# A change to a kernel

A Trainium2 kernel in raw Bass. Each change is traced through the code before it is run; then its result is given, and at the end why.

## The inputs

From the reference program:

~~~python
kernel_name = 'mk_hybrid_d1_jaxref_r8_64bb93'
~~~

The reference program's inputs, by name, type and shape:

~~~text
L0_attn_a_x: float32 [8, 512, 128]
L0_attn_a_Wq: float32 [128, 128]
L0_attn_a_Wk: float32 [128, 128]
L0_attn_a_Wv: float32 [128, 128]
L0_attn_a_Wb: float32 [16, 128]
L0_attn_a_Wo: float32 [128, 128]
L0_attn_a_conv_q: float32 [128, 4]
L0_attn_a_conv_k: float32 [128, 4]
L0_attn_a_conv_v: float32 [128, 4]
L0_attn_a_o_norm_w: float32 [8]
L0_attn_b_Wq: float32 [128, 128]
L0_attn_b_Wk: float32 [128, 128]
L0_attn_b_Wv: float32 [128, 128]
L0_attn_b_Wo: float32 [128, 128]
L0_attn_b_bo: float32 [128]
L0_ffn_Wg: float32 [128, 8]
L0_ffn_W1: float32 [8, 128, 256]
L0_ffn_W2: float32 [8, 256, 128]
~~~

## The kernel

This version passes the check below. Parts that the changes do not touch are left out, as marked.

~~~python
from contextlib import ExitStack
import concourse.bass as bass
from concourse import mybir
F32 = mybir.dt.float32
F32R = mybir.dt.float32r
I32 = mybir.dt.int32
ALU = mybir.AluOpType
ACT = mybir.ActivationFunctionType
AX_X = mybir.AxisListType.X
B, L, D = 8, 512, 128
H, HD = 16, 8
KC = 4
E, FF = 8, 256
EV = E // 2
CH = 64
NCH = L // CH
NT = B * CH
J = NT // 128
BS = 4
NB = CH // BS
O_GROUPS = ((0, 6), (6, 12), (12, NB))
PAIRS = BS * (BS - 1) // 2
FC = FF // 128
HV = HD + 1
# ... lines 25 to 42 left out
def bc(ap, axis, n):
    ap = ap.unsqueeze(axis)
    shape = list(ap.shape)
    shape[axis] = n
    return ap.to_broadcast(shape)
def build(nc, d, out):
    with ExitStack() as ctx:
# ... lines 50 to 55 left out
        causal = sb("causal", [128, CH])
        state_mask = sb("state_mask", [128, H, HV])
# ... lines 58 to 67 left out
        bo_rows = sb("bo_rows", [128, D])
        wg = sb("wg", [128, E])
        w1_h = sb("w1_h", [128, E, FF], F32R)
        w1_l = sb("w1_l", [128, E, FF], F32R)
        w2 = sb("w2", [128, E, FC, D])
        eps_ln = sb("eps_ln", [128, 1])
        eps_on = sb("eps_on", [128, 1])
        eps_l2 = sb("eps_l2", [128, 1])
        neg_l2 = sb("neg_l2", [128, 1])
        one_col = sb("one_col", [128, 1])
        x_in = sb("x_in", [128, J, D])
        bn6 = sb("bn6", [128, J, 6])
        mv = sb("mv", [128, J, 2])
        rstd = sb("rstd", [128, J])
        xn = sb("xn", [128, J, D])
        neg_mean = sb("neg_mean", [128, J])
        square_sum = sb("square_sum", [128, J])
        neg_meanf = sb("neg_meanf", [128, J])
        square_sumf = sb("square_sumf", [128, J])
        xnT_h = sb("xnT_h", [128, B, KC - 1 + CH], F32R)
        xnT_l = sb("xnT_l", [128, B, KC - 1 + CH], F32R)
        sig = sb("sig", [128, 3, NT])
        qkv = sb("qkv", [128, 3, NT])
        beta_T = sb("beta_T", [H, NT])
        squares = sb("squares", [128, J, D])
        sq = sig[:, 0:2]
        rqk = sb("rqk", [128, 2, NT])
        pin = sb("pin", [128, 2, HD, CH])
        beta_p = sb("beta_p", [128, CH])
        q_p = sb("q_p", [128, HD, CH])
        q_t = sb("q_t", [128, CH, HD])
        wv = sb("wv", [128, 2 * HD, CH])
        kk = sb("kk", [128, HD, PAIRS, NB])
# ... lines 101 to 107 stand in the diff
        hist = hist_mem[:].rearrange("p (n m d s) -> p n m d s", n=NB + 1, m=HD, d=HD)
        qk = sb("qk", [128, HD, BS, NB])
        qdot = sb("qdot", [128, BS, NB])
        group_size = max(end - first for first, end in O_GROUPS)
        oq_size = group_size * BS * HD * (HD + 1)
        oq_mem = sb("oq_mem", [128, 2 * oq_size])
        w1 = oq_mem[:, 0:E * FF].rearrange("p (e f) -> p e f", e=E)
        later_u = sb("later_u", [128, 2, group_size, HD])
        o_p = sb("o_p", [128, HD, CH])
        o_T = sb("o_T", [128, NT])
        orn = sb("orn", [128, NT])
        osq = orn
        on = sb("on", [128, NT])
        x_r = sb("x_r", [128, J, D])
        bn6f = sb("bn6f", [128, J, 6])
        mvf = sb("mvf", [128, J, 2])
        rstdf = sb("rstdf", [128, J])
        xf = sb("xf", [128, J, D])
        xfT = sb("xfT", [128, NT])
        logit = sb("logit", [128, J, E])
        lmax = sb("lmax", [128, J])
        lsub = sb("lsub", [128, J, E])
        beaten = sb("beaten", [128, J, E * E + E])
        above = beaten[:, :, 0:E * E].rearrange("p j (e f) -> p j e f", e=E)
        beside = beaten[:].rearrange("p j (b k) -> p j b k", b=EV)[:, :, :, E]
        rank = sb("rank", [128, J, E])
        chosen = sb("chosen", [128, J, E])
        pexp = sb("pexp", [128, J, E])
        pick = sb("pick", [128, J, E])
        psum = sb("psum", [128, J])
        rsum = sb("rsum", [128, J])
        gate = sb("gate", [128, J, E])
        gate_now = sb("gate_now", [128, J, E])
# ... lines 141 to 150 left out
        phi_k = sb("phi_k", [128, B, 2, CH])
        q_bd = prod_mem[:, 0:HD * NT].rearrange("p (h t) -> p h t", h=HD)
        phi_q = prod_mem[:, HD * NT:(HD + 1) * NT]
        v_bd = sb("v_bd", [128, B, NP, 2, HV])
        att_size, ktok_size, state_size = 2 * NP * 2 * CH, B * D, B * H * HV
# ... lines 156 to 159 left out
        state = sb("state", [128, B, H, HV])
        den = sb("den", [128, J, H])
        rden = sb("rden", [128, J, H])
        lin_at = [slice(oq_size + NT * k, oq_size + NT * (k + 1)) for k in range(3)]
# ... lines 164 to 173 left out
        before = sb("before", [128, 128])
# ... lines 175 to 197 left out
        gate_part = left_mem[:, 376:384].rearrange("p (s j) -> p s j", s=2)
        STEPS = max(ROOM) // TILE
        sizes = [("sel_shift", SLOTS * 2 * J * E), ("row_shift", SLOTS * 2 * J), ("past", E * STEPS), ("starts", E * E),
                 ("started", MOST_TILES * E), ("tile_row", MOST_TILES), ("tile_table", len(GROUPS) * MOST_TILES * 2),
                 ("pad_at", len(GROUPS) * E), ("tiles", 2 * E), ("first", MOST_TILES), ("expert", MOST_TILES),
                 ("offset", MOST_TILES), ("counts", E), ("shift", E)]
        low_at = {name: sum(size for _, size in sizes[:k]) for k, (name, _) in enumerate(sizes)}
        low = {name: oq_mem[:, low_at[name]:low_at[name] + size] for name, size in sizes}
        sel_shift = low["sel_shift"].rearrange("p (c e) -> p c e", e=E)
        row_shift = low["row_shift"]
        past = low["past"].rearrange("p (e k) -> p e k", e=E)
        starts = low["starts"].rearrange("p (e k) -> p e k", e=E)
        started = low["started"][0:1].rearrange("p (k e) -> p k e", e=E)
        tile_row = low["tile_row"][0:1]
        tile_table = low["tile_table"][0:1].bitcast(I32).rearrange("p (g k c) -> p g k c", g=len(GROUPS), c=2)
        tiles, starting, shift = low["tiles"][:, 0:E], low["tiles"][:, E:2 * E], low["shift"]
        pad_at = low["pad_at"][0:1].bitcast(I32).rearrange("p (g k) -> p g k", g=len(GROUPS))
        BUFFERS = 6
        ROWS_WHY = "a tile starts inside its expert's room, and a pad starts at an expert's count, which is less than the room by a tile"
        EXPERT_WHY = "a tile's expert is the number of experts, of seven, whose tiles start at or below it"
        pin_mem = pin[:].rearrange("p z d t -> p (z d t)")
        kk_mem = kk[:].rearrange("p d k n -> p (d k n)")
        part_mem = wv_part[:].rearrange("p f k n -> p (f k n)")
        even_mem = y_even[:].rearrange("p j d -> p (j d)")
        xs = [pin_mem[:, D * k:D * (k + 1)] for k in range(8)] + [even_mem[:, D * k:D * (k + 1)] for k in range(4)]
        hid_mem = hid[:].rearrange("p h f t -> p (h f t)")
        w1_tile = [(kk_mem, part_mem)[k // 3][:, FF * (k % 3):FF * (k % 3 + 1)] for k in range(4)] + [
            hid_mem[:, FF * k:FF * (k + 1)] for k in range(8)]
        wv_mem = wv[:].rearrange("p f t -> p (f t)")
        hid_tile = [wv_mem[:, 4 * TILE * k:4 * TILE * (k + 1)] for k in range(2)]
        qt_mem = (q_p[:].rearrange("p d t -> p (d t)"), q_t[:].rearrange("p t d -> p (t d)"))
        ys = [qt_mem[k // 2][:, 2 * D * (k % 2):2 * D * (k % 2 + 1)] for k in range(4)]
        xsT = [sig[:, 2, 2 * TILE * k:2 * TILE * (k + 1)] for k in range(2)]
# ... lines 231 to 238 stand in the diff
        s_beta = nc.dram_tensor("s_beta", [NCH, B, H, CH], F32, kind="Internal").ap()
        s_o = nc.dram_tensor("s_o", [B, H, HD, CH], F32, kind="Internal").ap()
        s_x = nc.dram_tensor("s_x", [NCH, 128, J * D], F32, kind="Internal").ap()
        s_xs = [nc.dram_tensor(f"s_xs{g}", [E * ROOM[g], D], F32, kind="Internal").ap() for g in range(len(GROUPS))]
        s_ys = [nc.dram_tensor(f"s_ys{g}", [TILE * TILES[g], D], F32, kind="Internal").ap()
                for g in range(len(GROUPS))]
        go, w_loaded, taps_ready = sem("go"), sem("w_loaded"), sem("taps_ready")
        pool_ready = sem("pool_ready")
        x_loaded, bn_done, mv_ready = sem("x_loaded"), sem("bn_done"), sem("mv_ready")
        rstd_log, rstd_ready, xn_ready = sem("rstd_log"), sem("rstd_ready"), sem("xn_ready")
        mean_ready, xn_centred, xn_squared = sem("mean_ready"), sem("xn_centred"), sem("xn_squared")
        meanf_ready, xf_centred, xf_squared = sem("meanf_ready"), sem("xf_centred"), sem("xf_squared")
        xn_transposed, xnT_ready, halo_kept = sem("xn_transposed"), sem("xnT_ready"), sem("halo_kept")
        xnT_rest, taps_scaled, prep_loaded = sem("xnT_rest"), sem("taps_scaled"), sem("prep_loaded")
        taps_high, taps_low, w1_split = sem("taps_high"), sem("taps_low"), sem("w1_split")
        taps_loaded = [sem(f"taps_loaded_{z}") for z in "kvq"]
        x1_loaded = sem("x1_loaded")
        first_bn, first_mv = sem("first_bn"), sem("first_mv")
        k_squared, k_norms, k_norm_max = sem("k_squared"), sem("k_norms"), sem("k_norm_max")
        k_norm_log, k_norm_ready = sem("k_norm_log"), sem("k_norm_ready")
        projected, sig_exp, sig_log = sem("projected"), sem("sig_exp"), sem("sig_log")
        sig_ready, beta_exp, beta_log = sem("sig_ready"), sem("beta_exp"), sem("beta_log")
        beta_ready, silu_ready = sem("beta_ready"), sem("silu_ready")
        squared, norms, norm_max = sem("squared"), sem("norms"), sem("norm_max")
        norm_log, norm_ready, qk_ready = sem("norm_log"), sem("norm_ready"), sem("qk_ready")
        qkv_stored, kv_loaded, q_loaded = sem("qkv_stored"), sem("kv_loaded"), sem("q_loaded")
        pre, kdot_ready, q_turned = sem("pre"), sem("kdot_ready"), sem("q_turned")
        taken, staged, step, o_part = sem("taken"), sem("staged"), sem("step"), sem("o_part")
        qk_products, qdot_ready = sem("qk_products"), sem("qdot_ready")
        oq_cleared, o_summed = sem("oq_cleared"), sem("o_summed")
        o_stored, o_loaded = sem("o_stored"), sem("o_loaded")
        o_squared, o_norms, o_log = sem("o_squared"), sem("o_norms"), sem("o_log")
        o_rnorm, on_ready, o_projected = sem("o_rnorm"), sem("on_ready"), sem("o_projected")
# ... lines 272 to 301 left out
        TAPS = [slice(KC, 2 * KC), slice(2 * KC, 3 * KC + 1), slice(0, KC)]
# ... lines 303 to 308 left out
        HALF = CH // 2
# ... lines 310 to 319 left out
        def numer_bank(c, j):
            return TB if j % 2 == 0 else MB if c else XB
# ... lines 322 to 331 left out
        def _(sp):
# ... lines 333 to 372 left out
            def pairs_in(c):
# ... lines 374 to 376 left out
                if due(last):
                    sp.wait_ge(staged, last)
# ... lines 379 to 432 left out
            def store_out(n, half):
                part = slice(J // 2 * half, J // 2 * (half + 1))
                sp.wait_ge(mixed, MIXES * (n - N1) + E + half)
                sp.dma_start(out[dense_route(n) - NCH][:, D * part.start:D * part.stop], x2[:, part].rearrange("p j d -> p (j d)")
# ... lines 437 to 667 left out
        def _(pool):
# ... lines 669 to 695 left out
            keys, values = wv[:, 0:HD], wv[:, HD:2 * HD]
            by_step = wv[:].rearrange("p f (n j) -> p f j n", j=BS)
# ... lines 698 to 700 left out
            def delta_keys(c):
                base = PRE_OPS * c
                pool.wait_ge(kv_loaded, 16 * 3 * (c + 1))
                if due(c):
                    pool.wait_ge(staged, 6 * c)
                tt(keys, pin[:, 0], bc(beta_p[:], 1, HD), ALU.mult).then_inc(pre, 1)
                pool.wait_ge(pre, base + 1)
                for i in range(BS - 1):
                    last = tt(kk[:, :, FIRST[i]:FIRST[i + 1]], by_step[:, 0:HD, i + 1:], bc(k_step[:, :, i], 2, BS - 1 - i),
                              ALU.mult)
                    last.then_inc(pre, 1)
                tt(values, pin[:, 1], bc(beta_p[:], 1, HD), ALU.mult).then_inc(pre, 1)
            def delta_solve(c):
                base = PRE_OPS * c + 2 + BS - 1
                pool.wait_ge(kdot_ready, c + 1)
                for i in range(BS - 1):
                    part = wv_part[:, :, 0:BS - 1 - i]
                    pool.wait_ge(pre, base + 2 * i)
                    tt(part, bc(by_step[:, :, i], 2, BS - 1 - i), bc(kdot[:, FIRST[i]:FIRST[i + 1]], 1, 2 * HD), ALU.mult
                       ).then_inc(pre, 1)
                    pool.wait_ge(pre, base + 2 * i + 1)
                    tt(by_step[:, :, i + 1:], by_step[:, :, i + 1:], part, ALU.subtract).then_inc(pre, 1)
            def delta_queries(c):
# ... lines 724 to 728 left out
                tt(qk[:, :, 1:3], bc(q_step[:, :, 1], 2, 2), k_step[:, :, 2:4], ALU.mult).then_inc(qk_products, 1)
                tt(qk[:, :, 3], q_step[:, :, 2], k_step[:, :, 3], ALU.mult).then_inc(qk_products, 1)
            def delta_outputs(c, g):
                first, end = O_GROUPS[g]
                n, at = slice(first, end), GROUP_OPS * (NG * c + g)
# ... lines 734 to 741 left out
                pool.wait_ge(step, 4 * (NB * c + end))
                if due(at):
                    pool.wait_ge(o_part, at)
                for i in range(2):
                    tt(later[:, i], u[:, n, :, 2 + i], bc(qdot[:, 1 + i, n], 2, HD), ALU.mult).then_inc(o_part, 1)
                for j in range(BS):
                    s_at = hist[:, first + (j > 0):end + (j > 0), :, :, BS]
                    tt(oq[:, :, j, :, 0:HD], s_at, bc(turned[:, n, j], 2, HD), ALU.mult
                       ).then_inc(o_part, 1)
                for j, k in ((0, 0), (2, 3)):
                    tt(oq[:, :, j, :, HD], u[:, n, :, k], bc(qdot[:, k, n], 2, HD), ALU.mult).then_inc(o_part, 1)
                pool.wait_ge(o_part, at + 2)
                tt(oq[:, :, 1, :, HD], later[:, 0], later[:, 1], ALU.add).then_inc(o_part, 1)
                pool.wait_ge(o_part, at + 2 + BS)
                rows = oq.rearrange("p n j m d -> p (n j m) d")
                tt(rows[:, :, HD // 2:HD], rows[:, :, 0:HD // 2], rows[:, :, HD // 2:HD], ALU.add).then_inc(o_part, 1)
            def moe_add(n, e):
# ... lines 759 to 761 left out
                tt(x_odd[:], x_odd[:], y_odd[:], ALU.add).then_inc(odd_added, 1)
            def moe_finish(n, even=x2):
# ... lines 764 to 766 left out
                tt(x_odd[:], x_odd[:], even[:], ALU.add).then_inc(odd_added, 1)
# ... lines 768 to 793 left out
            def lin_keep(c):
# ... lines 795 to 797 left out
                tt(x_keep[:], x_b[:], bc(bo_rows[:], 1, J), ALU.add).then_inc(kept, 1)
# ... lines 799 to 848 left out
        def _(act):
            def norm_centre(src, dst, neg_mean, c, mean_ready, centred):
                for j in range(J):
                    nc.scalar.activation(dst[:, j], src[:, j], ACT.Copy, scale=-1.0 / D, accum_out=neg_mean[:, j:j + 1]
# ... lines 853 to 856 left out
            def norm_rstd(dst, square_sum, rstd, own, c, centred, squared, log, ready, apart=squares):
# ... lines 858 to 862 left out
                nc.scalar.activation(rstd[:], square_sum[:], ACT.Ln, bias=eps_ln[:], scale=1.0 / D).then_inc(log, 1)
                act.wait_ge(log, c + 1)
                nc.scalar.activation(rstd[:], rstd[:], ACT.Exp, scale=-0.5).then_inc(ready, 1)
            def norm_scale(dst, rstd, c, ready, done):
                act.wait_ge(ready, c + 1)
                for j in range(J):
                    nc.scalar.activation(dst[:, j], dst[:, j], ACT.Copy, scale=rstd[:, j:j + 1]).then_inc(done, 1)
# ... lines 870 to 874 left out
                norm_rstd(xn, square_sum, rstd, c - 2, c, xn_centred, xn_squared, rstd_log, rstd_ready)
            def xn_scale(c):
                norm_scale(xn, rstd, c, rstd_ready, xn_ready)
            def prep_xn(c):
                xn_centre(c)
                xn_rstd(c)
                xn_scale(c)
            def first_lin_centre():
                act.wait_ge(xb_loaded, 16)
                act.wait_ge(xn_transposed, NCH)
                norm_centre(x_b, xn, neg_mean, NCH - 2, mean_ready, xn_centred)
            def first_lin_rstd():
                norm_rstd(xn, square_sum, rstd, NCH - 2, NCH, xn_centred, xn_squared, rstd_log, rstd_ready)
            def first_lin_scale():
                norm_scale(xn, rstd, NCH, rstd_ready, xn_ready)
            def lin_rstd(c):
                act.wait_ge(mv_ready, J * c)
                nc.scalar.activation(rstd[:], mv[:, :, 1], ACT.Ln, bias=eps_ln[:]).then_inc(rstd_log, 1)
                act.wait_ge(rstd_log, NCH + c + 1)
                nc.scalar.activation(rstd[:], rstd[:], ACT.Exp, scale=-0.5).then_inc(rstd_ready, 1)
            def delta_turn(c):
                act.wait_ge(q_loaded, 16 * (c + 1))
                if due(c):
                    act.wait_ge(o_part, NG * GROUP_OPS * c)
                nc.scalar.copy(q_t[:].rearrange("p t d -> p d t"), q_p[:]).then_inc(q_turned, 1)
            def delta_stage(c, late):
                if late:
                    if due(c):
                        act.wait_ge(step, 4 * NB * c - 1)
                else:
                    act.wait_ge(pre, PRE_OPS * (c + 1))
                    act.wait_ge(taps_low, len(TAPS))
                    if due(c):
# ... lines 908 to 917 stand in the diff
                    act.wait_ge(projected, 4 * c)
                if not first:
                    for x in (xnT_h, xnT_l):
                        nc.scalar.copy(x[:, :, 0:KC - 1], x[:, :, CH:CH + KC - 1]).then_inc(halo_kept, 1)
                    act.wait_ge(halo_kept, 2 * c)
                nc.scalar.copy(xnT_h[:, :, KC - 1:], bank[:, tb, :].rearrange("p (b t) -> p b t", b=B)
                               ).then_inc(xnT_ready, 1)
            def prep_sigmoid(c, z):
                src = bank[:, (QB, KB, QB)[z], :]
                act.wait_ge(projected, 4 * c + z + 1)
                nc.scalar.activation(sig[:, z], src, ACT.Exp, scale=-1.0).then_inc(sig_exp, 1)
                act.wait_ge(sig_exp, 3 * c + z + 1)
                nc.scalar.activation(sig[:, z], sig[:, z], ACT.Ln, bias=one_col[:]).then_inc(sig_log, 1)
                act.wait_ge(sig_log, 3 * c + z + 1)
                nc.scalar.activation(sig[:, z], sig[:, z], ACT.Exp, scale=-1.0).then_inc(sig_ready, 1)
            def prep_beta(c):
                act.wait_ge(projected, 4 * c + 4)
                if due(16 * 4 * c):
                    act.wait_ge(qkv_stored, 16 * 4 * c)
                nc.scalar.activation(beta_T[:], bank[0:H, KB, :], ACT.Exp, scale=-1.0).then_inc(beta_exp, 1)
                act.wait_ge(beta_exp, c + 1)
                nc.scalar.activation(beta_T[:], beta_T[:], ACT.Ln, bias=one_col[0:H]).then_inc(beta_log, 1)
                act.wait_ge(beta_log, c + 1)
                nc.scalar.activation(beta_T[:], beta_T[:], ACT.Exp, scale=-1.0).then_inc(beta_ready, 1)
            def prep_square(c):
                act.wait_ge(silu_ready, 3 * c + 2)
                nc.scalar.activation(sq, qkv[:, 0:2], ACT.Square).then_inc(squared, 1)
            def prep_norm(c):
                act.wait_ge(norms, c + 1)
                nc.scalar.activation(rqk[:], bank[:, QB:QB + 2, :], ACT.Relu, bias=neg_l2[:]).then_inc(norm_max, 1)
                act.wait_ge(norm_max, c + 1)
                nc.scalar.activation(rqk[:], rqk[:], ACT.Ln, bias=eps_l2[:]).then_inc(norm_log, 1)
                act.wait_ge(norm_log, c + 1)
                nc.scalar.activation(bank[:, QB:QB + 2, :], rqk[:], ACT.Exp, scale=-0.5).then_inc(norm_ready, 1)
# ... lines 952 to 954 left out
            def out_norm(c):
                act.wait_ge(o_norms, c + 1)
                nc.scalar.activation(orn[:], bank[:, MB, :], ACT.Ln, bias=eps_on[:], scale=1.0 / HD).then_inc(o_log, 1)
                act.wait_ge(o_log, c + 1)
                nc.scalar.activation(bank[:, MB, :], orn[:], ACT.Exp, scale=-0.5).then_inc(o_rnorm, 1)
            def lin_rstdf(n):
# ... lines 961 to 963 left out
                nc.scalar.activation(rstdf[:], rstdf[:], ACT.Exp, scale=-0.5).then_inc(rstdf_ready, 1)
            def moe_xfT(n):
# ... lines 966 to 968 left out
                nc.scalar.copy(xfT[:], bank[:, MB, :]).then_inc(xfT_ready, 1)
# ... lines 970 to 973 left out
            def moe_take(n):
# ... lines 975 to 978 left out
                nc.scalar.copy(gate_now[:], gate[:]).then_inc(gate_taken, 1)
            def moe_split(n):
# ... lines 981 to 983 left out
                nc.scalar.copy(xT_h[:], xfT[:]).then_inc(xT_ready, 1)
# ... lines 985 to 999 left out
            def last_xf(n):
                late, apart = xf_at[n % 2], orn[:].rearrange("p (j d) -> p j d", j=J)
                act.wait_ge(xr_ready, n + 1)
                act.wait_ge(xf_transposed, n - 1)
                norm_centre(x_late, late, neg_meanf, n, meanf_ready, xf_centred)
                norm_rstd(late, square_sumf, rstdf, n, n, xf_centred, xf_squared, rstdf_log, rstdf_ready, apart)
                norm_scale(late, rstdf, n, rstdf_ready, xf_ready)
            def moe_scale(n, e, wide=True, first=False):
# ... lines 1008 to 1020 left out
                for j in range(J):
                    last = nc.scalar.activation((x_odd if e == 1 else y_odd if e % 2 else y_even)[:, j],
                                                bank[:, y_bank(e, wide), 128 * j:128 * j + 128], ACT.Copy,
                                                scale=gate_now[:, j, e:e + 1])
                last.then_inc((even_scaled, odd_scaled)[e % 2], 1)
            def lin_xT(c):
# ... lines 1027 to 1029 left out
                nc.scalar.copy(xbT, bank[:, YB if c else KB, :]).then_inc(xnT_ready, 1)
# ... lines 1031 to 1104 left out
            def lin_heads(c, half):
                act.wait_ge(phi_ready, 3 * c + 1)
                part = slice(NT // 2 * half, NT // 2 * (half + 1))
                for h in range(HD):
                    last = nc.scalar.activation(q_bd[:, h, part], phi_q[:, part], ACT.Copy, scale=head_mask[:, h:h + 1])
                last.then_inc(qbd_ready, 1)
            def lin_v(c):
# ... lines 1112 to 1114 left out
                for par in range(2):
                    h = slice(64 * par, 64 * par + 64)
                    nc.scalar.copy(v_bd[h, :, :, par, 0:HD], bank[h, YB, :].rearrange(
                        "p (b n e) -> p b n e", b=B, n=NP)).then_inc(v_ready, 1)
            def lin_ktok(c, half):
                act.wait_ge(k_transposed, 2 * c + half + 1)
# ... lines 1121 to 1124 left out
                nc.scalar.copy(k_tok[:, 4 * half:4 * half + 4], bank[:, (YB, TB)[half], :].rearrange(
                    "p (b f) -> p b f", b=4)).then_inc(ktok_ready, 1)
            def lin_outT(c):
# ... lines 1128 to 1130 left out
                nc.scalar.copy(linT, bank[:, MB, :]).then_inc(linT_ready, 1)
            def tile_copy(p):
# ... lines 1133 to 1135 left out
                nc.scalar.copy(xsT[p % 2], bank[:, ZB + p % 2, 0:2 * TILE]).then_inc(tile_xT, 1)
# ... lines 1137 to 1141 left out
            def tile_take(p):
# ... lines 1143 to 1145 left out
                nc.scalar.copy(ys[p % len(ys)], bank[:, XB, 0:2 * D]).then_inc(tile_out, 1)
            def first_rstd(c):
# ... lines 1148 to 1152 left out
                nc.scalar.activation(rstd[:], rstd[:], ACT.Exp, scale=-0.5).then_inc(rstd_ready, 1)
            def taps_round(g):
                act.wait_ge(taps_scaled, g + 1)
                nc.scalar.copy(wtap_h[:, TAPS[g]], wtap[:, TAPS[g]]).then_inc(taps_high, 1)
            def first_sigmoid(c, r):
# ... lines 1158 to 1161 left out
                nc.scalar.activation(sig[:, z], bank[:, FIRST_BANKS[c][name], :], ACT.Exp, scale=-1.0).then_inc(sig_exp, 1)
# ... lines 1163 to 1165 left out
                nc.scalar.activation(sig[:, z], sig[:, z], ACT.Exp, scale=-1.0).then_inc(sig_ready, 1)
            def first_beta(c):
# ... lines 1168 to 1170 left out
                nc.scalar.activation(beta_T[:], bank[0:H, FIRST_BANKS[c]["beta"], :], ACT.Exp, scale=-1.0
# ... lines 1172 to 1175 left out
                nc.scalar.activation(beta_T[:], beta_T[:], ACT.Exp, scale=-1.0).then_inc(beta_ready, 1)
# ... lines 1177 to 1179 left out
            def first_norm(c, z):
# ... lines 1181 to 1186 left out
                nc.scalar.activation(at, rqk[:, z], ACT.Exp, scale=-0.5).then_inc((norm_ready, k_norm_ready)[z], 1)
            def w1_round():
                act.wait_ge(w_loaded, 16 * len(WEIGHTS))
                nc.scalar.copy(w1_h[:], w1).then_inc(w1_split, 1)
# ... lines 1191 to 1195 left out
            prep_xnT(0, first=True, tb=TB)
# ... lines 1197 to 1203 left out
            prep_xnT(1, tb=TB)
# ... lines 1205 to 1506 left out
        def _(pe):
# ... lines 1508 to 1522 left out
            def prep_project(c, z):
# ... lines 1524 to 1531 left out
                split_matmul(bank[:, (QB, KB, QB)[z], :],
                             [(KC * z + k, slice(k, k + CH)) for k in range(KC)]).then_inc(projected, 1)
            def prep_beta(c):
                pe.wait_ge(silu_ready, 3 * c + 2)
                split_matmul(bank[:, KB, :], [(3 * KC, slice(KC - 1, KC - 1 + CH))]).then_inc(projected, 1)
# ... lines 1537 to 1571 left out
            def moe_up(n, e):
# ... lines 1573 to 1575 left out
                for f in range(FC):
                    if due(FC * (E * n + e - 1) + f + 1):
                        pe.wait_ge(hid_ready, FC * (E * n + e - 1) + f + 1)
                    part = slice(128 * f, 128 * f + 128)
                    nc.tensor.matmul(bank[:, ZB + f, :], w1_h[:, e, part], xT_h[:], start=True, stop=False)
                    nc.tensor.matmul(bank[:, ZB + f, :], w1_h[:, e, part], xT_l[:], start=False, stop=False)
                    nc.tensor.matmul(bank[:, ZB + f, :], w1_l[:, e, part], xT_h[:], start=False, stop=True
                                     ).then_inc(z_ready, 1)
            def moe_down(n, e, wide=True, first=False):
# ... lines 1585 to 1592 left out
                elif first:
                    pe.wait_ge(step, 4 * NB * NCH)
                elif due(EV * n + e // 2):
                    pe.wait_ge(odd_scaled, EV * n + e // 2)
                for j in range(J):
                    tokens = slice(128 * j, 128 * j + 128)
# ... lines 1599 to 1606 left out
            def lin_turn(c):
# ... lines 1608 to 1612 left out
                for j in range(J):
                    last = nc.tensor.transpose(bank[:, YB if c else KB, 128 * j:128 * j + 128], xn[:, j], ident[:])
# ... lines 1615 to 1670 left out
            def first_project(c, name):
# ... lines 1672 to 1680 left out
                terms = [(3 * KC, slice(KC - 1, KC - 1 + CH))] if name == "beta" else [
                    (KC * "qkv".index(name) + k, slice(k, k + CH)) for k in range(KC)]
# ... lines 1683 to 1689 left out
            prep_transpose(0, tb=TB)
# ... lines 1691 to 1694 left out
            prep_transpose(1, tb=TB)
# ... lines 1696 to 1713 left out
            def lin_values(c):
                pe.wait_ge(xnT_ready, NCH + c + 1)
                if c == 0:
                    pe.wait_ge(step, 4 * NB * NCH)
                for b in range(B):
                    for par in range(2):
                        last = nc.tensor.matmul(bank[64 * par:64 * par + 64, YB, 64 * b:64 * b + 64],
                                                xbT[:, CH * b:CH * b + CH], wv_b[:, par], start=True, stop=True)
                last.then_inc(v_projected, 1)
            def lin_ktok(c, half):
                pe.wait_ge(phi_ready, 3 * (c + 1))
                if half == 0:
# ... lines 1726 to 1728 left out
                else:
                    pe.wait_ge(step, 4 * NB * NCH)
                for q in range(4):
                    last = nc.tensor.transpose(bank[:, (YB, TB)[half], 128 * q:128 * q + 128],
                                               phi_k[:, 4 * half + q].rearrange("p r t -> p (r t)"), ident[:])
                last.then_inc(k_transposed, 1)
            def lin_scores(c, j):
# ... lines 1736 to 1741 left out
                for p in range(2):
                    b = 2 * j + p
                    for par in range(2):
                        for r in range(2):
                            h = slice(64 * r, 64 * r + 64)
                            last = nc.tensor.matmul(
                                bank[64 * par:64 * par + 64, QB + r, 256 * p:256 * p + 256],
                                phi_k[h, b, 0], q_bd[h, par::2, CH * b:CH * b + CH],
# ... lines 1750 to 1757 left out
            def lin_numer(c, j):
# ... lines 1759 to 1770 left out
                for p in range(2):
                    b = 2 * j + p
                    o = bank[64 * p:64 * p + 64, numer_bank(c, j), 0:H * HV]
                    for r in range(2):
                        for i4 in range(4):
                            n = 4 * r + i4
                            last = nc.tensor.matmul(o[:, 2 * HV * n:2 * HV * n + 2 * HV], att[:, j % 2, r, p, i4],
                                             v_bd[:, b, n].rearrange("p r e -> p (r e)"), start=(n == 0),
                                             stop=(c == 0 and n == NP - 1), skip_group_check=True)
                    if c:
                        last = nc.tensor.matmul(o, phi_q[:, CH * b:CH * b + CH], state[:, b].rearrange("p h e -> p (h e)"),
                                         start=False, stop=True, skip_group_check=True)
                last.then_inc(numer, 1)
            def lin_state(c, k):
# ... lines 1785 to 1788 left out
                for b in range(3 * k, min(3 * k + 3, B)):
                    o = bank[:, TB, H * HV * (b % 3):H * HV * (b % 3) + H * HV]
# ... lines 1791 to 1861 left out
            def dense_down(n, e):
# ... lines 1863 to 1869 left out
                for j in range(J):
                    tokens = slice(128 * j, 128 * j + 128)
# ... lines 1872 to 2235 left out
        def _(dve):
            tt, ts, stt, red = (nc.vector.tensor_tensor, nc.vector.tensor_scalar, nc.vector.scalar_tensor_tensor,
                                nc.vector.tensor_reduce)
            def stats(src, b6, out_mv, bn_done, mv_ready, c):
                for j in range(J):
                    nc.vector.bn_stats(b6[:, j], src[:, j]).then_inc(bn_done, 1)
                done = held(dve, J * (c + 1))
                dve.wait_ge(go, 1)
                dve.wait_ge(bn_done, done)
                for j in range(J):
                    nc.vector.bn_aggr(out_mv[:, j], b6[:, j]).then_inc(mv_ready, 1)
            def normed(dst, src, mvt, r, j, done):
                ts(dst[:, j], src[:, j], mvt[:, j, 0:1], r[:, j:j + 1], ALU.subtract, ALU.mult).then_inc(done, 1)
            def prep_xnT_rest(c, tb=KB):
                dve.wait_ge(xnT_ready, c + 1)
                tt(xnT_l[:, :, KC - 1:], bank[:, tb, :].rearrange("p (b t) -> p b t", b=B),
                   xnT_h[:, :, KC - 1:].bitcast(F32), ALU.subtract).then_inc(xnT_rest, 1)
            def prep_silu(c, z):
                dve.wait_ge(sig_ready, 3 * c + z + 1)
                if z == 0:
                    if due(16 * 4 * c):
                        dve.wait_ge(qkv_stored, 16 * 4 * c)
                tt(qkv[:, z], bank[:, (QB, KB, QB)[z], :], sig[:, z], ALU.mult).then_inc(silu_ready, 1)
            def prep_qk(c):
                dve.wait_ge(norm_ready, c + 1)
                stt(qkv[:, 0], qkv[:, 0], QSCALE, bank[:, QB, :], ALU.mult, ALU.mult).then_inc(qk_ready, 1)
                tt(qkv[:, 1], qkv[:, 1], bank[:, KB, :], ALU.mult).then_inc(qk_ready, 1)
            def delta_take(c, first=False):
                if first:
                    nc.vector.memset(hist[:, 0, :, :, BS], 0.0).then_inc(taken, 1)
                else:
                    dve.wait_ge(step, 4 * NB * c)
                    dve.wait_ge(o_part, GROUP_OPS * (NG * (c - 1) + 1))
# ... lines 2269 to 2275 stand in the diff
                if n:
# ... lines 2277 to 2289 stand in the diff
                tt(hist[:, n, :, :, 0:BS], bc(u[:, n], 2, HD), bc(k_now[2 * n // NB][:, :, t], 1, HD), ALU.mult).then_inc(step, 1)
            def delta_state(c, n):
                dve.wait_ge(step, 4 * (NB * c + n) + 3)
                red(hist[:, n + 1, :, :, BS], hist[:, n], AX_X, ALU.add).then_inc(step, 1)
            def delta_kdot(c):
                dve.wait_ge(pre, PRE_OPS * c + BS)
                red(kdot[:], kk[:].rearrange("p d k n -> p k n d"), AX_X, ALU.add).then_inc(kdot_ready, 1)
            def delta_qdot(c):
                dve.wait_ge(qk_products, 3 * (c + 1))
                red(qdot[:, 0], qk[:, :, 0].rearrange("p d n -> p n d"), AX_X, ALU.add).then_inc(qdot_ready, 1)
                red(qdot[:, 1:], qk[:, :, 1:].rearrange("p d k n -> p k n d"), AX_X, ALU.add, negate=True
                    ).then_inc(qdot_ready, 1)
            def delta_sum(c, g):
                first, end = O_GROUPS[g]
                dve.wait_ge(o_part, GROUP_OPS * (NG * c + g + 1))
                dve.wait_ge(oq_cleared, 2)
                if g == 0:
                    if due(c):
                        dve.wait_ge(o_stored, 16 * c)
                red(o_p[:, :, BS * first:BS * end].rearrange("p m t -> p t m"),
                    oq_mem[:, oq_size * (g % 2):oq_size * (g % 2) + (end - first) * BS * HD * (HD + 1)].rearrange(
                        "p (t m d) -> p t m d", m=HD, d=HD + 1)[:, :, :, HD // 2:], AX_X, ALU.add).then_inc(o_summed, 1)
            def out_on(c):
                dve.wait_ge(o_rnorm, c + 1)
                tt(on[:], o_T[:], bank[:, MB, :], ALU.mult).then_inc(on_ready, 1)
            def out_residual(c, x_r=x_r):
                dve.wait_ge(o_projected, c + 1)
                dve.wait_ge(xr_loaded, 16 * (c + 1))
                tt(x_r[:], x_r[:], bank[:, MB, :].rearrange("p (j d) -> p j d", j=J), ALU.add).then_inc(xr_ready, 1)
            def moe_xn(n, src, j):
                if j == 0:
                    dve.wait_ge(rstdf_ready, n + 1)
# ... lines 2322 to 2325 left out
            def moe_logits(n):
# ... lines 2327 to 2329 left out
                red(lmax[:], lp, AX_X, ALU.max).then_inc(route, 1)
            def moe_above(n):
                dve.wait_ge(route, ROUTE_OPS * n + 2)
                lp = bank[:, MB, 0:J * E].rearrange("p (j e) -> p j e", j=J)
                tt(above, bc(logit[:], 2, E), bc(lp, 3, E), ALU.is_gt).then_inc(route, 1)
                tt(lsub[:], lp, bc(lmax[:], 2, E), ALU.subtract).then_inc(lsub_ready, 1)
            def moe_ties(n):
                dve.wait_ge(route, ROUTE_OPS * n + 3)
                lp = bank[:, MB, 0:J * E].rearrange("p (j e) -> p j e", j=J)
                tt(above[:, :, 4:8, 0:4], bc(logit[:, :, 0:4], 2, 4), bc(lp[:, :, 4:8], 3, 4), ALU.is_ge).then_inc(route, 1)
                for b in (0, 4):
                    tt(above[:, :, b + 2:b + 4, b:b + 2], bc(logit[:, :, b:b + 2], 2, 2), bc(lp[:, :, b + 2:b + 4], 3, 2),
# ... lines 2342 to 2346 left out
            def moe_ranks(n, close=False):
                dve.wait_ge(route, ROUTE_OPS * n + 7)
                red(routing(close)[0], above, AX_X, ALU.add).then_inc(route, 1)
# ... lines 2350 to 2354 left out
            def moe_pick_sum(n, close=False):
                dve.wait_ge(route, ROUTE_OPS * n + 9)
                red(psum[:], routing(close)[1], AX_X, ALU.add).then_inc(route, 1)
# ... lines 2358 to 2360 left out
            def moe_weights(n, close=False):
# ... lines 2362 to 2364 left out
                tt(gate[:], routing(close)[1], bc(rsum[:], 2, E), ALU.mult).then_inc(gate_ready, 1)
# ... lines 2366 to 2383 left out
            def moe_mix(n, e):
# ... lines 2385 to 2391 left out
                for j in range(J):
                    last = stt((y_even if e == E - 2 else x2)[:, j], bank[:, XB, 128 * j:128 * j + 128], gate_now[:, j, e:e + 1],
                               (x2 if e else x_r)[:, j], ALU.mult, ALU.add)
                last.then_inc(added, 1)
            def moe_add(n, e):
# ... lines 2397 to 2401 left out
                tt(x2[:], y_even[:], x2[:] if e else rows_at[dense_route(n)], ALU.add).then_inc(added, 1)
            def dense_mix(n, e):
# ... lines 2404 to 2411 left out
                for j in range(J):
                    last = stt(x2[:, j], bank[:, y_bank(e, True), 128 * j:128 * j + 128], gate_now[:, j, e:e + 1],
                               x2[:, j] if e else rows_at[dense_route(n)][:, j], ALU.mult, ALU.add)
# ... lines 2415 to 2428 left out
            def taps_scale(g):
                z = (1, 2, 0)[g]
                rows = slice(KC * z, KC * z + KC)
# ... lines 2432 to 2434 left out
                tt(wtap[:, rows], bc(wqkv[:, z], 1, KC), wtap[:, rows], ALU.mult).then_inc(taps_scaled, 1)
# ... lines 2436 to 2456 left out
            by_step = wv[:].rearrange("p f (n j) -> p f j n", j=BS)
            k_step = pin[:, 0].rearrange("p d (n j) -> p d j n", j=BS)
            def first_keys():
                dve.wait_ge(kv_loaded, 16 * 3)
                tt(wv[:, 0:HD], pin[:, 0], bc(beta_p[:], 1, HD), ALU.mult).then_inc(pre, 1)
                dve.wait_ge(pre, 1)
                for i in range(BS - 1):
                    tt(kk[:, :, FIRST[i]:FIRST[i + 1]], by_step[:, 0:HD, i + 1:], bc(k_step[:, :, i], 2, BS - 1 - i),
                       ALU.mult).then_inc(pre, 1)
                tt(wv[:, HD:2 * HD], pin[:, 1], bc(beta_p[:], 1, HD), ALU.mult).then_inc(pre, 1)
            def first_solve():
                base = 2 + BS - 1
                dve.wait_ge(kdot_ready, 1)
                for i in range(BS - 1):
                    part = wv_part[:, :, 0:BS - 1 - i]
                    dve.wait_ge(pre, base + 2 * i)
                    tt(part, bc(by_step[:, :, i], 2, BS - 1 - i), bc(kdot[:, FIRST[i]:FIRST[i + 1]], 1, 2 * HD), ALU.mult
                       ).then_inc(pre, 1)
                    dve.wait_ge(pre, base + 2 * i + 1)
                    tt(by_step[:, :, i + 1:], by_step[:, :, i + 1:], part, ALU.subtract).then_inc(pre, 1)
# ... lines 2477 to 2551 left out
            def step1(i, prep=True, out=True, moe=True, ahead=True, first=False, dense=True):
                delta_take(i, first)
                for blk in range(NB):
# ... lines 2555 to 2567 left out
            prep_xnT_rest(0, tb=TB)
# ... lines 2569 to 2574 left out
            prep_xnT_rest(1, tb=TB)
# ... lines 2576 to 2607 left out
            def lin_phi(c):
# ... lines 2609 to 2611 left out
                else:
                    dve.wait_ge(step, 4 * NB * NCH)
                stt(phi_q, bank[:, QB, :], 0.0, phi_min[:, 0], ALU.max, ALU.add).then_inc(phi_ready, 1)
                for r in range(2):
                    stt(phi_k[:, :, r], bank[:, KB, :].rearrange("p (b t) -> p b t", b=B), 0.0,
                        phi_min[:, 1].rearrange("p (b t) -> p b t", b=B), ALU.max, ALU.add).then_inc(phi_ready, 1)
            def lin_att(c, j):
# ... lines 2619 to 2623 left out
                tt(att[:, j % 2].rearrange("p r b i t -> p (r b i) t"),
                   bank[:, QB:QB + 2, :].rearrange("p r (n t) -> p (r n) t", t=CH),
                   bc(causal[:], 1, 16), ALU.mult).then_inc(att_ready, 1)
            def lin_out(c, j):
# ... lines 2628 to 2630 left out
                src = bank[:, numer_bank(c, j), 0:H * HV].rearrange("p (h e) -> p h e", h=H)
                ts(den[:, j], src[:, :, HD], LIN_EPS, None, ALU.add).then_inc(lin_part, 1)
# ... lines 2633 to 2635 left out
                tt(lin[:, j].rearrange("p (h e) -> p h e", h=H), src[:, :, 0:HD], bc(rden[:, j], 2, HD), ALU.mult
                   ).then_inc(lin_ready, 1)
            def lin_state(c, k):
                dve.wait_ge(state_parts, 3 * c + k + 1)
                nb = min(3, B - 3 * k)
                tt(dstate[:, 3 * k:3 * k + nb].rearrange("p b h e -> p b (h e)"),
                   bank[:, TB, 0:nb * H * HV].rearrange("p (b f) -> p b f", b=nb),
                   bc(state_mask[:].rearrange("p h e -> p (h e)"), 1, nb), ALU.mult).then_inc(state_masked, 1)
                if k == 2:
                    dve.wait_ge(state_masked, 3 * (c + 1))
                    dve.wait_ge(numer, J * (c + 1))
                    tt(state[:], state[:], dstate, ALU.add).then_inc(state_ready, 1)
            def lin_residual(c):
                dve.wait_ge(lin_projected, c + 1)
                dve.wait_ge(kept, c + 1)
                tt(x3_at[c], x_keep[:], bank[:, MB, :].rearrange("p (j d) -> p j d", j=J), ALU.add).then_inc(x3_ready, 1)
# ... lines 2652 to 2656 left out
            def select(n):
# ... lines 2658 to 2668 left out
                for j in range(J):
                    dve.wait_ge(selected, done + (3 if j == 0 else 4 + j))
                    tt(ahead[:, slot(n), j + 1], ahead[:, slot(n), j], mask[:, slot(n), j], ALU.add).then_inc(selected, 1)
            def rows(n):
# ... lines 2673 to 2675 left out
                tt(sel_row, sel[:, slot(n)], bc(place_at, 1, 2), ALU.mult).then_inc(route_part, 1)
                dve.wait_ge(route_part, 4 * k + 1)
                red(row_sum[:, slot(n)], sel_row, AX_X, ALU.add).then_inc(route_part, 1)
                dve.wait_ge(route_part, 4 * k + 2)
                nc.vector.tensor_copy(row_at[:, k], row_sum[:, slot(n)]).then_inc(rows_ready, 1)
            def gates(n):
# ... lines 2682 to 2685 left out
                tt(sel_gate, sel[:, slot(n)], bc(routing(True)[1], 1, 2), ALU.mult).then_inc(route_part, 1)
# ... lines 2687 to 2689 left out
                red(gate_part, sel_gate, AX_X, ALU.add).then_inc(route_part, 1)
                dve.wait_ge(route_part, 4 * k + 4)
                dve.wait_ge(psum_inv, n + 1)
                tt(gate_of[:, k], gate_part, bc(rsum[:], 1, 2), ALU.mult).then_inc(gate_ready, 1)
            def table(g):
                one, many, base = slice(0, 1), TILES[g], TABLE_OPS * g
# ... lines 2696 to 2702 left out
                tt(past[:, :, 0:steps], bc(counts, 2, steps), bc(tile_steps[:, 0:steps], 1, E), ALU.is_gt).then_inc(tabled, 1)
                dve.wait_ge(tabled, base + 3)
                red(tiles, past[:, :, 0:steps], AX_X, ALU.add).then_inc(tabled, 1)
                dve.wait_ge(tabled, base + 4)
                tt(starts, bc(tiles, 1, E), lower[:], ALU.mult).then_inc(tabled, 1)
                dve.wait_ge(tabled, base + 5)
                red(starting, starts, AX_X, ALU.add).then_inc(tabled, 1)
                dve.wait_ge(tabled, base + 6)
                tt(started[:, 0:many], bc(number, 2, E), bc(starting[one], 1, many), ALU.is_ge).then_inc(tabled, 1)
                red(total[:], low["tiles"][one, E - 1:2 * E:E], AX_X, ALU.add).then_inc(tabled, 1)
                dve.wait_ge(tabled, base + 8)
                red(expert, started[:, 0:many, 1:], AX_X, ALU.add).then_inc(tabled, 1)
                ts(tile_row[:, 0:many], number, total[:], None, ALU.is_lt).then_inc(tabled, 1)
                dve.wait_ge(tabled, base + 9)
                tt(started[:, 0:many], started[:, 0:many], bc(starting[one], 1, many), ALU.mult).then_inc(tabled, 1)
                nc.vector.tensor_copy(tile_table[:, g, 0:many, 1], expert).then_inc(tabled, 1)
                dve.wait_ge(tabled, base + 11)
                red(first, started[:, 0:many], AX_X, ALU.max).then_inc(tabled, 1)
# ... lines 2721 to 2725 left out
                stt(tile_table[:, g, 0:many, 0], expert, float(ROOM[g]), tile_row[:, 0:many], ALU.mult, ALU.add).then_inc(tabled, 1)
                stt(shift, starting, float(TILE), expert_at[:, g], ALU.mult, ALU.subtract).then_inc(tabled, 1)
            def back(g):
                k, count = SPARSE.index(GROUPS[g][0]), len(GROUPS[g])
                rows_of = slice(0, 2 * J * count)
                dve.wait_ge(tabled, TABLE_OPS * g + 17)
                dve.wait_ge(route_part, 4 * (k + count))
                tt(sel_shift[:, rows_of], sel[:, 0:count].rearrange("p c s j e -> p (c s j) e"),
                   bc(shift, 1, 2 * J * count), ALU.mult).then_inc(tabled, 1)
                dve.wait_ge(tabled, TABLE_OPS * g + 18)
                red(row_shift[:, rows_of], sel_shift[:, rows_of], AX_X, ALU.add).then_inc(tabled, 1)
                dve.wait_ge(tabled, TABLE_OPS * g + 19)
                tt(back_at[:, k:k + count].rearrange("p c s j -> p (c s j)"), row_sum[:, 0:count].rearrange("p c s j -> p (c s j)"),
                   row_shift[:, rows_of], ALU.add).then_inc(tabled, 1)
            def combine(n):
                k, x = SPARSE.index(n), rows_at[n]
                dve.wait_ge(gathered[k % 2], 16 * 2 * J * (k // 2 + 1))
                for s in range(2):
                    if s:
                        dve.wait_ge(combined, 2 * k + 1)
                    for j in range(J):
                        last = stt(x[:, j], gathered_at[k % 2][:, s, j], gate_of[:, k, s, j:j + 1], x[:, j],
                                   ALU.mult, ALU.add)
# ... lines 2749 to 2950 left out
def kernel(**inputs):
# ... lines 2952 to 2957 left out
    def rows(x):
        x = x.reshape(J, 2, NCH, CH, D).transpose(2, 1, 3, 0, 4)
# ... lines 2960 to 2962 left out
    arrays = {
# ... lines 2964 to 2978 left out
        "causal": (p[:, None] % CH <= np.arange(CH)[None]).astype(f),
        "lower": np.broadcast_to((np.arange(E)[None] < np.arange(E)[:, None]).astype(f), (128, E, E)),
        "state_mask": np.broadcast_to((p[:, None, None] // HD == np.arange(H)[None, :, None]), (128, H, HV)).astype(f),
# ... lines 2982 to 2990 left out
    y = r.results[0]["out_x"].reshape(NCH, 2, CH, J, D).transpose(3, 1, 0, 2, 4)
    return np.ascontiguousarray(y.reshape(B, L, D))
~~~

## The check

Each version is built for the chip and then run in the instruction-level simulator with its race detector on. The run must end, and the outputs must be finite and agree with the reference within bounds. A version can fail by a data race, a semaphore race, a deadlock, NaN or inf, wrong values, a read of memory that it has not written, or a refusal by the build. The simulator fills memory that was never written with NaN and refuses most reads of bytes that still belong to an earlier tile. The race detector takes semaphore waits and drains, with what follows from them, as order. Queue order serves between TensorE's matmuls and transposes, except in the row-tile case below; on another engine it does not order a compute instruction's write after an earlier compute instruction's read, whatever the distance. It also counts as data races, when nothing orders them, two engines on one PSUM bank and 32-partition quadrant, reads included; two matmuls from different row tiles of one tiling mode into one bank and quadrant; and two Pool instructions in which different Q7 cores both read or both write the same 16 partitions, the cores being counted from each operand's start partition. A wait on an engine's compute instruction covers its earlier compute instructions. Most reads of SBUF or PSUM bytes last written under another tensor's name are refused, padding included.

## Change 1, to the kernel above

~~~diff
--- before.py
+++ after.py
@@ -101,7 +101,7 @@
         kdot = sb("kdot", [128, PAIRS, NB])
         wv_part = sb("wv_part", [128, 2 * HD, BS - 1, NB])
         prod_mem = sb("prod_mem", [128, CH * HD * HV])
-        prod = prod_mem[:].rearrange("p (n m e j) -> p n m e j", n=NB, m=HD, e=HV)
+        prod = prod_mem[:].rearrange("p (n a m e j) -> p n a m e j", n=NB, a=BS // 2, m=HD, e=HV)
         wtap = prod_mem[:, 0:(3 * KC + 1) * D].rearrange("p (k f) -> p k f", f=D)
         u = sb("u", [128, NB, HD, BS])
         hist_mem = sb("hist_mem", [128, (NB + 1) * HD * HD * (BS + 1)])
@@ -231,8 +231,9 @@
         gathered_at = [m[:, 0:2].rearrange("p s (j d) -> p s j d", j=J) for m in (sig, qkv)]
         bank = ctx.enter_context(nc.psum_tensor("bank", [128, 8, 512], F32))
         TB, QB, KB, MB, XB, ZB, YB = 0, 1, 2, 3, 4, 5, 7
-        nw, k_now = [[bank[:, at, HD * CH // 2 * part:HD * CH // 2 * (part + 1)].rearrange("p (d t) -> p d t", d=HD)
-                      for at in (TB, YB)] for part in range(2)]
+        staged_at = [[bank[:, at, HD * CH // 2 * part:HD * CH // 2 * (part + 1)] for at in (TB, YB)] for part in range(2)]
+        nw = [half.rearrange("p (n a d j) -> p n a d j", n=NB // 2, a=BS // 2, d=HD) for half in staged_at[0]]
+        k_now = [half.rearrange("p (d t) -> p d t", d=HD) for half in staged_at[1]]
         def y_bank(e, wide):
             return YB if wide and e % 2 else XB
         s_qkv = nc.dram_tensor("s_qkv", [NCH, 3, B, D, CH], F32, kind="Internal").ap()
@@ -908,10 +909,11 @@
                         act.wait_ge(step, 4 * (NB * c - NB // 2) - 1)
                 t = slice(HALF * late, HALF * late + HALF)
                 n = slice(NB // 2 * late, NB // 2 * late + NB // 2)
-                nc.scalar.activation(nw[late], wv[:, 0:HD, t], ACT.Copy, scale=-1.0).then_inc(staged, 1)
+                nc.scalar.activation(nw[late].rearrange("p n a d j -> p (n a) d j"),
+                                     wv[:, 0:HD, t].rearrange("p d (x j) -> p x d j", j=2), ACT.Copy, scale=-1.0).then_inc(staged, 1)
                 nc.scalar.copy(k_now[late], pin[:, 0, :, t]).then_inc(staged, 1)
-                nc.scalar.copy(prod[:, n, :, HD].rearrange("p n m j -> p m n j"),
-                               wv[:, HD:2 * HD, t].rearrange("p m (n j) -> p m n j", j=BS)).then_inc(staged, 1)
+                nc.scalar.copy(prod[:, n, :, :, HD].rearrange("p n a m j -> p (n a) m j"),
+                               wv[:, HD:2 * HD, t].rearrange("p m (x j) -> p x m j", j=2)).then_inc(staged, 1)
             def prep_xnT(c, first=False, tb=KB):
                 act.wait_ge(xn_transposed, c + 1)
                 if due(4 * c):
@@ -2269,7 +2271,6 @@
                     red(hist[:, 0, :, :, BS], hist[:, NB, :, :, BS].unsqueeze(3), AX_X, ALU.add).then_inc(taken, 1)
                 dve.wait_ge(taken, c + 1)
             def delta_products(c, n, first=False):
-                t = slice(BS * (n % (NB // 2)), BS * (n % (NB // 2)) + BS)
                 for g, (begin, _) in enumerate(O_GROUPS):
                     if g and n == begin - 1 and not first:
                         dve.wait_ge(o_part, GROUP_OPS * (NG * (c - 1) + g + 1))
@@ -2277,13 +2278,16 @@
                     dve.wait_ge(step, 4 * (NB * c + n))
                 if n in (0, NB // 2):
                     dve.wait_ge(staged, 6 * c + (5 if n else 2))
-                tt(prod[:, n, :, 0:HD], bc(hist[:, n, :, :, BS], 3, BS), bc(nw[2 * n // NB][:, :, t], 1, HD),
-                   ALU.mult).then_inc(step, 1)
+                state_now = hist[:, n, :, :, BS].rearrange("p m d -> p (m d)").unsqueeze(1).unsqueeze(3)
+                tt(prod[:, n, :, :, 0:HD].rearrange("p a m d j -> p a m (d j)"),
+                   state_now.to_broadcast([128, BS // 2, HD * HD, 2]),
+                   bc(nw[2 * n // NB][:, n % (NB // 2)].rearrange("p a d j -> p a (d j)"), 2, HD), ALU.mult).then_inc(step, 1)
             def delta_u(c, n):
                 dve.wait_ge(step, 4 * (NB * c + n) + 1)
                 if n in (0, NB // 2):
                     dve.wait_ge(staged, 6 * c + (6 if n else 3))
-                red(u[:, n], prod[:, n].rearrange("p m e j -> p m j e"), AX_X, ALU.add).then_inc(step, 1)
+                red(u[:, n].rearrange("p m (a j) -> p a m j", j=2), prod[:, n].rearrange("p a m e j -> p (a m) j e"), AX_X, ALU.add
+                    ).then_inc(step, 1)
             def delta_outer(c, n):
                 t = slice(BS * (n % (NB // 2)), BS * (n % (NB // 2)) + BS)
                 dve.wait_ge(step, 4 * (NB * c + n) + 2)
~~~

### Trace

1. The diff, in order.
   - `prod` over `prod_mem` goes from axes (n m e j), j=4, to (n a m e j), a=2, j=2.
   - The bank views: `nw` (banks TB, YB, first 256 words) becomes (n a d j); `k_now` (next 256 words) keeps (d t).
   - `delta_stage`: ACT's first and third copies use new output and input views. `staged` still rises three times per call.
   - `delta_products`: local `t` is removed, and `tt` gets new views of `prod`, `hist` and `nw`. `step` still +1.
   - `delta_u`: `red` gets new views of `u` and `prod`. `step` still +1.

2. Sizes. `prod_mem` has CH*HD*HV = 64*8*9 = 4608 words. The new axes give 16*2*8*9*2 = 4608, with strides n 288, a 144, m 18, e 2, j 1. Each half of `nw` has HD*CH//2 = 256 words, and 8*2*8*2 = 256, with strides n 32, a 16, d 2, j 1. No tensor grows, so no space sum is needed.

3. Does `staged_at` keep the banks in place? The old comprehension had part outermost and bank innermost, so `nw` was [TB words 0:256, YB words 0:256] and `k_now` was [TB 256:512, YB 256:512]. `staged_at[0]` and `staged_at[1]` are those same two lists. `delta_outer` still indexes `k_now[2 * n // NB][:, :, t]` with its own printed `t`, and that layout is unchanged.

4. First copy, late=0. The output `"p n a d j -> p (n a) d j"` merges n (stride 32) and a (stride 16, count 2) because 2*16 = 32, giving [128,16,8,2]. The input `wv[:, 0:HD, t]` is [128,8,32], split into x=16, j=2 and turned to [128,16,8,2]. Token t = 2x+j with x = 2n+a, so t = 4n+2a+j. For n=3, a=1, j=0 that is token 14, at nw word 96+16 = 112 plus 2d. Three free dims, and an fp32 write to PSUM by ACT, which is legal. late=1 takes tokens 32..63 into YB with n counted from 0 again.

5. Third copy. `prod[:, n, :, :, HD]` is [128,8,2,8,2]; n stride 288 = 2*144, so (n a) merges to 16 at stride 144, giving [128,16,8,2]. The input is `wv[:, HD:2*HD, t]` as [128,16,8,2]. The value of row m and token 4n+2a+j lands at 288n+144a+18m+16+j, the e=8 slot. Early covers n 0..7 and late covers n 8..15.

6. The product, n=0. The output `prod[:, 0, :, :, 0:HD]` merges (d j) since d stride 2 = 2*1, giving [128,2,8,16] with strides 144, 18, 1. The second input is nw[0][:, 0], as [128,2,16], broadcast over m to [128,2,8,16] with strides 16, 0, 1. For the state, hist strides are m 40 and d 5, and 8*5 = 40, so (m d) merges to 64 at stride 5; after both unsqueezes and the broadcast it is [128,2,64,2] with strides 0, 5, 0. Each operand has three free dims, which the s3s3d3 layout named in the Trainium skill's page on DVE scalar operands and state allows.

7. Do these operands pair correctly? Output element k is a*128 + m*16 + d*2 + j. The state's walk is a*128 + (8m+d)*2 + j, the same number. Sample a=1, m=3, d=5, j=1: output 128+48+11 = 187; state 128+29*2+1 = 187, which reads hist m=3, d=5. The key reads a=1, (d j)=11, so d=5, j=1. The values pair correctly when elements are streamed in access-pattern order.

8. Is the shape difference a fault? [128,2,64,2] beside [128,2,8,16] has equal counts, 256 per partition, but unequal axes. The engine consumes three independent step/count patterns, so the hardware rule is met. Whether the builder's `tensor_tensor` compares axis lengths is in no printed line, and the Trainium skill does not say. Passing TensorE code does pair unlike shapes, such as the 256-wide bank slice with `q_bd[h, par::2, ...]` of [64,4,64], but that is a different builder. This stays a risk, not a shown refusal.

9. The reduction. The input (a m) merges since 8*18 = 144: [128,16,2,9] with strides 18, 1, 2. The output `u[:, n]` split as (a j) is [128,2,8,2] with strides 2, 4, 1. Output order is a*16+m*2+j; reduced input order is (8a+m)*2+j. These are equal, 32 results each. `u[m, 2a+j]` is then the sum of eight negated products plus the value, for token 4n+2a+j, as `delta_outer` and `delta_outputs` (u[..., 2+i]) expect. The shape difference is the same question as in step 8. The summation over e keeps its order.

10. Could the moved words cross an ordering line? All moves in `prod` stay inside one n block of 288 words, and inside it e<8 and e=8 remain disjoint. For c=0, n=0 the product waits for `staged` 2 and `delta_u` for 3; at n=8 the waits are 5 and 6. ACT's third copy may run beside the product, but it touches e=8 words only. For PSUM, ACT's third copy reads `wv` and writes `prod`, both in SBUF, so bank TB has no ACT access after `staged` 2. At n=8 both YB copies are counted by 5.

11. Reuse at c=1. The early stage waits for `step` 4*(16-8)-1 = 31; n=7 of chunk 0 has base 28, so product 29, u 30 and outer 31 are done. The late stage waits 63: n=15 has base 60, outer 63. Every last reader of TB, YB and each value slot is covered. For c=7 the same sums give 4*(112-8)-1 = 415 and 447.

12. `wtap` lies over words 0:1664 of `prod_mem`. Early value copies reach those words, after `act.wait_ge(taps_low, len(TAPS))`. Products come later through `staged`. The tensor name is `prod_mem` throughout, so no foreign-name read arises. The per-n word set is unchanged, so later `q_bd` and `phi_q` aliases meet the same extents.

13. Every n block gets 32 value words and 256 product words before 288 are reduced: 32+256 = 288, nothing unwritten. In `delta_products` the lines around the removed `t` are printed, and none uses it. `HALF` and `n` remain defined in `delta_stage`.

14. Weighing. Indices, waits and bank separation all close. The riskiest new access is the state operand [128,2,64,2] beside [128,2,8,16], with its sibling in `red`. Equal counts and equal element order (step 7) close it for values; only an unseen axis check could refuse it. The forecast is a pass, with a build refusal as the main alternative.

Verdict before the run: it passes the check (chance of passing: 72 in 100).

### Result

The version passed the check. It also gave the right result on a Trainium2 chip.

## Why change 1 passed

A near version failed with a data race:

~~~text
PsumBankConflict: PSUM bank conflict (core 0): DVE READ(bank) and the earlier Activation WRITE(bank) both use PSUM bank 0, partitions 0-31, and nothing orders them: the earlier instruction is Activation instruction #74 and engine DVE is only synchronized with Activation instructions through #68.
Prior Instruction I-3727 : ACT Activation out=[dt.float32@bank_set+256:[[4096, 128], [1, 256]]] in=[dt.float32@wv_set+32:[[1024, 128], [2, 16], [64, 8], [1, 2]], 0, -1, 0] func=ActivationFunctionType.Copy  update:S[staged]++1
[cut]
~~~

From that version to this one:

~~~diff
--- before.py
+++ after.py
@@ -232,5 +232,5 @@
         bank = ctx.enter_context(nc.psum_tensor("bank", [128, 8, 512], F32))
         TB, QB, KB, MB, XB, ZB, YB = 0, 1, 2, 3, 4, 5, 7
-        staged_at = [[bank[:, at, HD * CH // 2 * part:HD * CH // 2 * (part + 1)] for part in range(2)] for at in (TB, YB)]
+        staged_at = [[bank[:, at, HD * CH // 2 * part:HD * CH // 2 * (part + 1)] for at in (TB, YB)] for part in range(2)]
         nw = [half.rearrange("p (n a d j) -> p n a d j", n=NB // 2, a=BS // 2, d=HD) for half in staged_at[0]]
         k_now = [half.rearrange("p (d t) -> p d t", d=HD) for half in staged_at[1]]
~~~

The new views regroup equal element counts, and state, key and output walk the same order, so the values hold. The easiest place to break was the bank split behind `nw` and `k_now`. Its line ends `for at in (TB, YB)] for part in range(2)]`, so `staged_at[0]` is the key operand's first half of TB and of YB. Early staging then fills only bank TB and late staging only YB. DVE works on TB for the first eight blocks and touches YB from block 8, behind `dve.wait_ge(staged, 6 * c + (5 if n else 2))`.

The near version swapped the two loops, so `nw` became both halves of TB. Its message shows the late key copy: the input starts at `wv_set+32` and the output at `bank_set+256`, 256 words in bank 0. A DVE read of bank 0 had nothing ordering it with that write. The message does not name the read; it is likely a `delta_products` read of `nw[0]`. That the words are disjoint does not help. The rule, in the message and in the Trainium skill's page on PSUM, is one engine at a time per bank and 32-partition quadrant. The late copy waits for the previous chunk's steps, not for the current early blocks. The near version on a chip: not run.

The trace in hindsight. The forecast was right. Step 3 decided it by fixing which bank each half gets; step 11 covers reuse. Step 10 is false in "so bank TB has no ACT access after `staged` 2": at chunk 1 the early copies write TB again, raising `staged` to 7 and 8, after `step` 31 as step 11 counts. Within chunk 0, what keeps ACT off TB is also that late copies 4 and 5 go to YB, not only where the third copy reads and writes. The remaining counts recompute correctly (187, 1664, 31, 63, 415, 447). The doubt in step 8, unlike axis lengths in `tensor_tensor` and the reduction, rested on an unseen builder check; the pass settles it for these shapes, and the correct chip result supports the element order there.

To carry over. When a change rebuilds nested lists of PSUM views that ACT fills while DVE reads, expand the comprehension by hand and check that each half written during the other half's reads is in another bank, not merely at other words.
